# A change to a kernel

A Trainium2 kernel in raw Bass. Each change is traced through the code before it is run; then its result is given, and at the end why.

## The inputs

The reference program's inputs, by name, type and shape:

~~~text
x: float32 [8, 512, 2048]
ctx_4096: float32 [8, 512, 2048]
mask_Bx1x4096_ff1: float32 [8, 1, 2048]
g_xattn: float32 [1]
g_ffn: float32 [1]
L0_xattn_Wq: float32 [256, 512]
L0_xattn_bq: float32 [256]
L0_xattn_Wk: float32 [256, 512]
L0_xattn_bk: float32 [256]
L0_xattn_Wv: float32 [256, 512]
L0_xattn_bv: float32 [256]
L0_xattn_Wo: float32 [512, 256]
L0_xattn_bo: float32 [512]
L0_ffn_router_weight: float32 [64, 2048]
L0_ffn_router_bias: float32 [64]
L0_ffn_expert_bias: float32 [64, 2048]
~~~

## The kernel

This version passes the check below. Parts that the changes do not touch are left out, as marked.

~~~python
from contextlib import ExitStack
import concourse.bass as bass
from concourse import mybir
F32 = mybir.dt.float32
F32R = mybir.dt.float32r
BF16 = mybir.dt.bfloat16
F16 = mybir.dt.float16
ALU = mybir.AluOpType
ACT = mybir.ActivationFunctionType
AX = mybir.AxisListType
NB, D, S = 8, 512, 2048
DT = D // 128
E = 256
H, DH = 8, 32
W = 128
U = 256
NU = S // U
SB = S // 128
NX = 64
EPS = 1e-5
BIG = 1e9
QSCALE = 1.0 / float(DH) ** 0.5
def bf16_parts(v):
    import numpy as np
    parts, rest = [], np.float32(v)
    for _ in range(3):
        bits = np.array([rest], np.float32).view(np.uint32)
        bits = (bits + 0x7FFF + ((bits >> 16) & 1)) & np.uint32(0xFFFF0000)
        p = bits.view(np.float32)[0]
        parts.append(float(p))
        rest = np.float32(rest - p)
    return parts
SLOTS = dict(
    rows=-11.75, z32=-25.75, z_hi=-17, z_lo=-17.5, q=-11, q_ev=-12, k=-9, k_ev=-6.5,
    c_hi=-13.25, c_lo=-10.5, v=-10, v_ev=-6.75, v_gap=-5,
    S=0, top=2.75, split=5.75, MT=7.5, mt_ev=9, ST=13.5, exp=16.25, DEN=18.25, PV=20.75, rc=19, on=21,
    gelu=24, mg=5, ot_hi=25.5, ot_lo=29.25, WO=30, WO_gap=1.5, xt=32, x1=35.25, bn2=39.5,
    h=35.75, hT=39.75, hT_gap=0.25, ht_hi=42.25, ht_lo=44.25, R=49.75,
    norm2=25.25, L=33.5, LT=35.25, c_top=35.75, c_exp=39.25, c_w=41.25, wT=43, wt_hi=43.5, wt_lo=42.5, mix=44.5, m_gap=0.25,
    sx=44.75, sx_gap=1.5, x2=46.5, rl=54.75, rl_gap=1,
    x_1=0.5, x_gap=3.75, bn1=66.75, bn1_gap=1.75, norm1=96.75,
)
G_IDENT, G_MXB = 2, 8
V_SUM, V_PICK, V_ROWS, V_SEL, V_ONES3, V_IDB, V_BQ = 3, 5, 9, 11, 12, 13, 14
V_KEEP, V_SW = 4, 6
def gated_block_kernel(nc, x, ctx, mask, g_x, g_f, wqT, wkT, wvT, woT, bq, bk, bv, bo, wrT, rb, eb, out):
    with ExitStack() as st:
        def sb(name, shape, dt=F32):
            return st.enter_context(nc.sbuf_tensor(name, shape, dt))
        def pb(name):
            return st.enter_context(nc.psum_tensor(name, [128, 512], F32))
        def sem(name):
            return st.enter_context(nc.semaphore("s_" + name))
        def f32(ap):
            return ap.bitcast(F32)
        TU = NB * NU
        TP = 2 * TU
        NC, NV, NRW, NR, NO = 2, 4, 3, 7, 3
        C = SLOTS
        X = [sb(f"X{i}", [128, DT, S]) for i in range(2)]
# ... lines 61 to 67 left out
        eb2 = sb("eb2", [128, S], F32R)
# ... lines 69 to 76 left out
        P = sb("P", [128, 4, 2, 2, W])
        v32 = [sb(f"v32_{i}", [128, E]) for i in range(NV)]
        mx = [sb(f"mx{i}", [128, 4, 4]) for i in range(2)]
        mr = sb("mr", [128, 4, 4])
        mxb = sb("mxb", [128, 4, 8, 4], BF16)
        mxT = [sb(f"mxT{i}", [128, W], BF16) for i in range(2)]
        sel = [sb(f"sel{i}", [128, 4, W], BF16) for i in range(NRW)]
# ... lines 84 to 92 left out
        ident = sb("ident", [128, 128])
# ... lines 94 to 96 left out
        xt = [sb(f"xt{i}", [128, 2, U]) for i in range(2)]
        cst = sb("cst", [128, 24])
        idb = sb("idb", [128, 128], BF16)
        rbb = sb("rbb", [128, NX])
        bnst = sb("bnst", [128, DT, 4, 6])
        mv = sb("mv", [128, DT, 2])
        bn2 = sb("bn2", [128, DT, 4, 6])
        mv2 = sb("mv2", [128, DT, 2])
        ln1 = [sb(f"ln1_{i}", [128, 3, DT]) for i in range(2)]
        ln2 = sb("ln2", [128, 3, DT])
        L = sb("L", [128, D])
        swb = sb("swb", [128, NX])
        dm = sb("dm", [128, DT])
        lg = sb("lg", [128, DT, NX])
        lr = sb("lr", [128, DT, NX])
        ex = sb("ex", [128, DT, NX])
        w2 = sb("w2", [128, DT, 2 * NX])
        t8 = sb("t8", [128, DT, 8])
        sc = sb("sc", [128, DT, 8])
        wt_hi = sb("wt_hi", [128, DT, 128], F32R)
        wt_lo = sb("wt_lo", [128, DT, 128], F32R)
        onef = sb("onef", [128, 128])
        half = sb("half", [128, DT])
        ring = [pb(f"ring{i}") for i in range(NR)]
        PR = pb("PR")
        BQ, BK, TG, TF, BV, BO = 0, 2, 4, 5, 6, 8
        stage = X[1]
        wst = stage[:, 0, :].rearrange("p (k n) -> p k n", k=DT)
        wvst = stage[:, 3, 1024:2048].rearrange("p (k n) -> p k n", k=DT)
        wost = stage[:, 1, 1024:2048].rearrange("p (k n) -> p k n", k=2)
        wrst = stage[:, 3, 0:1024].rearrange("p (k n) -> p k n", k=SB)
        ebst = stage[:, 2, :]
        mT = stage[:, 1, 0:128]
        keep = stage[:, 1, 128:320].bitcast(BF16).rearrange("p (k i) -> p k i", k=3)
        mneg = stage[:, 1, 320:448]
        rows_d = nc.dram_tensor("rows_d", (3, 128, 128), BF16, kind="Internal").ap()
# ... lines 133 to 136 left out
        sm_small, sm_wq, sm_wk, sm_wv, sm_mT, sm_wo = (sem("w_" + n) for n in ("x", "q", "k", "v", "mT", "o"))
        sm_rb, sm_wr, sm_eb, sm_rowsd = (sem("w_" + n) for n in ("rb", "r", "eb", "rows"))
        g_set, v_set, v_w, v_m, a_w, a_tg, pe_set = (sem(n) for n in (
            "g_set", "v_set", "v_w", "v_m", "a_w", "a_tg", "pe_set"))
        x_half = [sem(f"xh{t}") for t in range(DT)]
        x_in = [[sem(f"x{i}_{t}") for t in range(DT)] for i in range(2)]
        cx_in = [sem(f"cx{i}") for i in range(NC)]
        rows_in = [sem(f"rows{i}") for i in range(NRW)]
        mg_in = [sem(f"mg{i}") for i in range(2)]
        out_done = [sem(f"out{t}") for t in range(DT)]
        bn1_v, agg1_v, neg1_v, rstd1_g = (sem(n) for n in ("bn1", "agg1", "neg1", "rstd1"))
        z32_g, zhi_a, zlo_g, qk_pe, q_a, k_v = (sem(n) for n in ("z32", "zhi", "zlo", "qk", "q", "k"))
        cxhi_a, cxlo_g, v_pe, v_a = (sem(n) for n in ("cxhi", "cxlo", "vpe", "v"))
        s_pe, mx_v, part_v, mt_pe, mt_a, st_pe, exp_a, den_pe, pv_pe, rc_v, on_v = (sem(n) for n in (
            "S", "mx", "part", "MT", "mxT", "ST", "exp", "DEN", "PV", "rc", "on"))
        gelu_a, othi_a, otlo_g, wo_pe, xt_v, x1_g = (sem(n) for n in ("gelu", "othi", "otlo", "WO", "xt", "x1"))
        bn2_v, agg2_v, neg2_v, rstd2_g, h_a, ht_pe, hthi_a, htlo_v, r_pe = (sem(n) for n in (
            "bn2", "agg2", "neg2", "rstd2", "h", "hT", "hthi", "htlo", "R"))
        l_a, lt_pe, dm_v, lg_v, t8_v, neg_v, mr_v, sel_v, ex_a, w2_v, ac_v = (sem(n) for n in (
            "L", "LT", "dm", "lg", "t8", "neg", "mr", "sel", "ex", "w2", "ac"))
        wm_v, wT_pe, wthi_a, wtlo_v, mix_pe, sx_a, x2_v = (sem(n) for n in (
            "wm", "wT", "wthi", "wtlo", "mix", "sx", "x2"))
        TICKS = range(-32 * 8, 8 * (128 * (NB + 1) + 96))
        SPLIT = -48
        def due(t, lag, slots=16, count=TU):
            n, r = divmod(t - round(8 * lag), round(8 * slots))
            return (n,) if r == 0 and 0 <= n < count else ()
        def batch(t, lag):
            return due(t, 128 + lag, 128, NB)
        def x_loaded(b, t):
            return x_in[b % 2][t], 16 * (1 + 4 * (b // 2)) if b % 2 == 0 else 16 * 4 * (b // 2 + 1)
        def out_value(b):
            return 16 * 4 * (b + 1)
        block = st.enter_context(nc.Block())
        free = [(-10 ** 6, i, None, 0) for i in range(NR)]
        bank_of = {}
        def take(key, t, held, freed_by, n):
            at, i, last_reader, k = min(free)
            free.remove((at, i, last_reader, k))
            bank_of[key] = i, last_reader, k
            free.append((t + round(8 * held), i, freed_by, n))
        for t in TICKS:
# ... lines 179 to 190 left out
            for u in due(t, C["ST"]):
                for g in range(4):
                    take(("ST", 4 * u + g), t, C["exp"] - C["ST"] + g / 2, exp_a, 4 * u + g + 1)
            for u in due(t, C["DEN"]):
                take(("DEN", u), t, C["rc"] - C["DEN"], rc_v, u + 1)
            for u in due(t, C["PV"]):
                take(("PV", u), t, C["on"] - C["PV"], on_v, u + 1)
            for j in range(2):
                for u in due(t, C["WO"] + C["WO_gap"] * j):
                    take(("WO", 2 * u + j), t, C["xt"] - C["WO"], xt_v, 2 * u + j + 1)
            for a in range(2):
                for u in due(t, C["hT"] + C["hT_gap"] * a):
                    take(("hT", 2 * u + a), t, C["ht_lo"] - C["hT"], htlo_v, 2 * u + a + 1)
            for b in batch(t, C["LT"]):
                take(("LT", b), t, C["c_top"] - C["LT"], dm_v, 2 * b + 2)
            for b in batch(t, C["wT"]):
                take(("wT", b), t, C["wt_lo"] - C["wT"], wtlo_v, b + 1)
            for i in range(16):
                for b in batch(t, C["mix"] + C["m_gap"] * i):
                    take(("mix", b * 16 + i), t, C["x2"] - C["mix"], x2_v, b * 16 + i + 1)
        def bank(kind, n):
            return ring[bank_of[kind, n][0]]
        @block.tensor
        def _(e):
            def keep_on(o, n):
                for _ in range(n):
                    e.matmul(o, wqk_hi[:, 0, 0:128], eb2[:, 0:512], True, True)
            def project(u, kind):
                _, freed, n = bank_of["qk"[kind], u]
                if freed:
                    e.wait_ge(freed, n)
                if u == 0:
                    e.wait_ge(v_w, kind + 1)
                if kind == 0:
                    e.wait_ge(zhi_a, u + 1)
# ... lines 226 to 234 left out
            def v_mm(p):
# ... lines 236 to 238 left out
                if p == 0:
                    e.wait_ge(v_w, 3)
                e.wait_ge(cxhi_a, p + 1)
                e.wait_ge(cxlo_g, p + 1)
# ... lines 243 to 269 left out
            def turn_max(u):
                _, freed, n = bank_of["MT", u]
                if freed:
                    e.wait_ge(freed, n)
                if u == 0:
                    e.wait_ge(v_set, V_IDB)
                if u == TU - 1:
                    keep_on(bank("MT", u)[:], 14)
                e.wait_ge(part_v, 4 * (u + 1))
                e.transpose(bank("MT", u)[:, 0:W // 2].bitcast(BF16), mxb[:].rearrange("p g k w -> p (g k w)"),
                            idb[:]).then_inc(mt_pe, 1)
# ... lines 281 to 304 left out
            def sums(u):
                _, freed, n = bank_of["DEN", u]
                if freed:
                    e.wait_ge(freed, n)
                e.wait_ge(exp_a, 4 * (u + 1))
                for g in range(4):
                    last = e.matmul(bank("DEN", u)[32 * g:32 * g + 32, :], ones32[:], P[:, g, :, :, :].rearrange("p m w i -> p (m w i)"), True, True)
                last.then_inc(den_pe, 1)
# ... lines 313 to 325 left out
            def project_out(u, j):
# ... lines 327 to 329 left out
                if u == 0 and j == 0:
                    e.wait_ge(v_w, 5)
                if j == 0:
                    if u == TU - 1:
# ... lines 334 to 344 left out
            def r_turn(u, a):
                n = 2 * u + a
                _, freed, k = bank_of["hT", n]
                if freed:
                    e.wait_ge(freed, k)
                if a == 0:
                    if u >= TU - 2:
                        keep_on(bank("hT", n)[:], 8 if u == TU - 2 else 16)
                    e.wait_ge(h_a, u + 1)
                for t in range(DT):
                    last = e.transpose(bank("hT", n)[:, t * 128:(t + 1) * 128], hc[u % 2][:, t, a * 128:(a + 1) * 128], ident[:])
                last.then_inc(ht_pe, 1)
            def r_mm(u, a):
                n = 2 * u + a
                b, c = divmod(u, NU)
                if n == 0:
                    e.wait_ge(v_w, 6)
                    e.wait_ge(v_m, V_SW)
                if c == 0 and a == 0 and b:
                    e.wait_ge(l_a, b)
                e.wait_ge(htlo_v, n + 1)
                e.matmul(PR[:], wr2[:, 2 * c + a, :], ht_hi[a][:], c == 0 and a == 0, False)
                e.matmul(PR[:], wr2[:, 2 * c + a, :], ht_lo[a][:], False, c == NU - 1 and a == 1).then_inc(r_pe, 1)
            def c_turn(b):
                _, freed, k = bank_of["LT", b]
                if freed:
                    e.wait_ge(freed, k)
                if b == NB - 1:
                    keep_on(bank("LT", b)[:], 3)
                e.wait_ge(l_a, b + 1)
                for t in range(DT):
                    last = e.matmul(bank("LT", b)[:, t * NX:(t + 1) * NX], L[:, t * 128:(t + 1) * 128], id2[:], True, True)
                last.then_inc(lt_pe, 1)
            def w_turn(b):
                _, freed, k = bank_of["wT", b]
                if freed:
                    e.wait_ge(freed, k)
                if b == NB - 1:
                    keep_on(bank("wT", b)[:], 20)
                e.wait_ge(w2_v, 4 * (b + 1))
                for t in range(DT):
                    last = e.transpose(bank("wT", b)[:, t * 128:(t + 1) * 128], w2[:, t, :], ident[:])
                last.then_inc(wT_pe, 1)
            def mix(b, t, c):
                i = (b * DT + t) * 4 + c
                _, freed, k = bank_of["mix", i]
                if freed:
                    e.wait_ge(freed, k)
                if t == 0 and c == 0:
                    if b == 0:
                        e.wait_ge(v_w, 7)
                    if b == NB - 1:
                        keep_on(bank("mix", i)[:], 5)
                    e.wait_ge(wtlo_v, b + 1)
                cols = slice(c * 512, (c + 1) * 512)
                e.matmul(bank("mix", i)[:], wt_hi[:, t, :], eb2[:, cols], True, False)
                e.matmul(bank("mix", i)[:], wt_lo[:, t, :], eb2[:, cols], False, True).then_inc(mix_pe, 1)
            for t in TICKS:
                if t == SPLIT:
                    e.wait_ge(v_set, V_SUM)
                    e.wait_ge(sm_wr, 16)
                    for k in range(SB):
                        last = e.matmul(PR[:, 0:NX], onef[:], wrst[:, k, :], k == 0, k == SB - 1)
                    last.then_inc(pe_set, 1)
                for u in due(t, C["S"]):
# ... lines 410 to 441 left out
        def _(e):
            def load_ctx(p):
                b, w = divmod(p, S // W)
                if p >= NC:
                    e.wait_ge(cxlo_g, p - NC + 1)
                e.dma_start(cx[p % NC][:], cv[b][:, :, w * W:(w + 1) * W]).then_inc(cx_in[p % NC], 16)
            def load_weight(u):
                b, c = divmod(u, NU)
                if u >= 2:
                    e.wait_ge(xt_v, 2 * (u - 1))
                e.dma_start(mg[u % 2][:], mflat[b:b + 1, c * U:(c + 1) * U].to_broadcast([128, U])).then_inc(mg_in[u % 2], 16)
            def load_rows(u):
                if u >= NRW:
                    e.wait_ge(st_pe, u - NRW + 1)
                elif u == 0:
                    e.wait_ge(sm_rowsd, 16)
                    e.wait_ge(v_set, V_SEL)
                for g in range(4):
                    e.dma_start(sel[u % NRW][32 * g + 12:32 * g + 15, :, :].rearrange("k (m w) i -> k m (w i)", m=2),
                                rows_d[:, 2 * u:2 * u + 2, :].rearrange("k w i -> k (w i)").unsqueeze(1).to_broadcast(
                                    [3, 2, U])).then_inc(rows_in[u % NRW], 16)
            def load_x(b, t, c):
                if b >= 2:
                    e.wait_ge(out_done[t], out_value(b - 2))
                e.dma_start(X[b % 2][:, t, c * 512:(c + 1) * 512],
                            xv[b, t, :, c * 512:(c + 1) * 512]).then_inc(x_in[b % 2][t], 16)
            def store(b, t, c):
                e.wait_ge(x2_v, (b * DT + t) * 4 + c + 1)
                e.dma_start(ov[b, t, :, c * 512:(c + 1) * 512], X[b % 2][:, t, c * 512:(c + 1) * 512]).then_inc(out_done[t], 16)
# ... lines 471 to 481 left out
            e.dma_start(wost, woT.rearrange("(k p) n -> p k n", p=128)).then_inc(sm_wo, 16)
            e.dma_start(rbb[:], rb[None, :].to_broadcast([128, NX])).then_inc(sm_rb, 16)
            e.dma_start(wrst, wrT.rearrange("(k p) n -> p k n", p=128)).then_inc(sm_wr, 16)
            e.dma_start(ebst[0:NX, :], eb).then_inc(sm_eb, 16)
            e.dma_start(ebst[NX:128, :], eb).then_inc(sm_eb, 16)
            for t in TICKS:
                for u in due(t, C["rows"]):
# ... lines 489 to 501 left out
                for i in due(t, C["x_1"], C["x_gap"], 16):
                    if i == 0:
                        e.wait_ge(v_w, 7)
                        e.wait_ge(sm_rowsd, 16)
                        e.wait_ge(v_m, V_SW)
# ... lines 507 to 510 left out
        def _(e):
            def z_high(u):
                if u:
                    e.wait_ge(qk_pe, 2 * u)
                e.wait_ge(z32_g, u + 1)
                e.activation(z_hi[:], z32[:], ACT.Copy).then_inc(zhi_a, 1)
            def q_full(u):
                if u >= 2:
                    e.wait_ge(st_pe, u - 1)
                if u == 0:
                    e.wait_ge(v_set, V_BQ)
                e.wait_ge(qk_pe, 2 * u + 1)
                e.activation(q32[u % 2][:, 0, :], bank("q", u)[:, 0:U], ACT.Identity, bias=cst[:, BQ:BQ + 1])
                e.activation(q32[u % 2][:, 1, :], bank("q", u)[:, U:2 * U], ACT.Identity,
                             bias=cst[:, BQ + 1:BQ + 2]).then_inc(q_a, 1)
            def c_high(p):
                if p:
                    e.wait_ge(v_pe, p)
                e.wait_ge(cx_in[p % NC], 16 * (p // NC + 1))
                e.activation(cx_hi[:], cx[p % NC][:], ACT.Copy).then_inc(cxhi_a, 1)
            def v_full(p):
                if p >= NV and p % 2 == 0:
                    e.wait_ge(pv_pe, (p - NV) // 2 + 1)
                e.wait_ge(v_pe, p + 1)
                e.activation(v32[p % NV][:], bank("v", p)[:, 0:E], ACT.Copy).then_inc(v_a, 1)
            def max_turned(u):
                if u >= 2:
                    e.wait_ge(st_pe, u - 1)
                e.wait_ge(mt_pe, u + 1)
                e.activation(mxT[u % 2][:], bank("MT", u)[:, 0:W // 2].bitcast(BF16), ACT.Copy).then_inc(mt_a, 1)
            def expo(u):
                if u:
                    e.wait_ge(pv_pe, u)
                e.wait_ge(st_pe, u + 1)
                for g in range(4):
                    e.activation(P[:, g, :, :, :].rearrange("p m w i -> p (m w i)"), bank("ST", 4 * u + g)[:], ACT.Exp).then_inc(exp_a, 1)
            def gelu(u):
                e.wait_ge(on_v, u + 1)
                for m in range(2):
                    last = e.activation(o32[u % NO][:, m, :], o32[u % NO][:, m, :], ACT.Gelu, bias=cst[:, BV + m:BV + m + 1])
                last.then_inc(gelu_a, 1)
            def o_high(u):
                if u:
                    e.wait_ge(wo_pe, 2 * u)
                e.wait_ge(gelu_a, u + 1)
                e.activation(ot_hi[:], o32[u % NO][:], ACT.Copy).then_inc(othi_a, 1)
            def r_full(u):
                b, c = divmod(u, NU)
                if u >= 2:
                    e.wait_ge(ht_pe, 2 * (u - 1))
                e.wait_ge(x1_g, 2 * (u + 1))
                for t in range(DT):
                    last = e.activation(hc[u % 2][:, t, :], X[b % 2][:, t, c * U:(c + 1) * U], ACT.Identity,
                                        bias=ln1[b % 2][:, 0, t:t + 1])
                last.then_inc(h_a, 1)
            def r_high(u, a):
                n = 2 * u + a
                if u:
                    e.wait_ge(r_pe, n - 1)
                e.wait_ge(ht_pe, n + 1)
                e.activation(ht_hi[a][:], bank("hT", n)[:], ACT.Copy).then_inc(hthi_a, 1)
            def c_logits(b):
                if b:
                    e.wait_ge(lt_pe, b)
                e.wait_ge(r_pe, 2 * NU * (b + 1))
                e.activation(L[:], PR[:], ACT.Copy).then_inc(l_a, 1)
            def c_exp(b):
                e.wait_ge(neg_v, b + 1)
                for t in range(DT):
                    last = e.activation(ex[:, t, :], lg[:, t, :], ACT.Exp, bias=sc[:, t, 0:1], accum_out=sc[:, t, 1:2])
                last.then_inc(ex_a, 1)
            def w_high(b):
                if b:
                    e.wait_ge(mix_pe, 16 * b)
                e.wait_ge(wT_pe, b + 1)
                e.activation(wt_hi[:], bank("wT", b)[:].rearrange("p (q t) -> p q t", q=DT), ACT.Copy).then_inc(wthi_a, 1)
            def scale_x(b, t):
                if t == 0:
                    e.wait_ge(ac_v, b + 1)
                    e.wait_ge(h_a, NU * (b + 1))
                xs = X[b % 2][:, t, :]
                e.activation(xs, xs, ACT.Identity, bias=sc[:, t, 7:8], scale=sc[:, t, 6:7]).then_inc(sx_a, 1)
            e.dma_start(cst[:, TG:TG + 1], g_x[None, :].to_broadcast([128, 1])).then_inc(sm_small, 16)
            e.dma_start(cst[:, TF:TF + 1], g_f[None, :].to_broadcast([128, 1])).then_inc(sm_small, 16)
            e.dma_start(cst[:, BQ:BQ + 2], bq).then_inc(sm_small, 16)
            e.dma_start(cst[:, BK:BK + 2], bk).then_inc(sm_small, 16)
            e.dma_start(cst[:, BV:BV + 2], bv).then_inc(sm_small, 16)
            e.dma_start(cst[:, BO:BO + 4], bo).then_inc(sm_small, 16)
            e.wait_ge(sm_small, 96)
            e.activation(cst[:, TG:TG + 2], cst[:, TG:TG + 2], ACT.Tanh).then_inc(a_tg, 1)
            e.wait_ge(sm_wq, 16)
            e.activation(wqk_hi[:, :, 0:E], wst[:, :, 0:E], ACT.Copy, scale=QSCALE).then_inc(a_w, 1)
            e.wait_ge(sm_wk, 16)
            e.activation(wqk_hi[:, :, E:2 * E], wst[:, :, E:2 * E], ACT.Copy).then_inc(a_w, 1)
            e.wait_ge(sm_wv, 16)
            e.activation(wv_hi[:], wvst, ACT.Copy).then_inc(a_w, 1)
            for t in TICKS:
                if t == SPLIT:
                    e.wait_ge(v_w, 4)
                    e.activation(wo_hi[:], wost, ACT.Copy).then_inc(a_w, 1)
                    e.wait_ge(sm_wr, 16)
                    e.activation(wr2[:, :, 0:NX], wrst, ACT.Copy).then_inc(a_w, 1)
                    e.wait_ge(sm_eb, 32)
                    e.activation(eb2[:], ebst, ACT.Copy).then_inc(a_w, 1)
                for u in due(t, C["z_hi"]):
                    z_high(u)
                for u in due(t, C["q_ev"]):
                    q_full(u)
                for w in range(2):
                    lag = (8 + C["v_gap"]) * w
                    for u in due(t, lag + C["c_hi"]):
                        c_high(2 * u + w)
                    for u in due(t, lag + C["v_ev"]):
# ... lines 624 to 647 left out
        def _(e):
            def k_full(u):
                if u >= 2:
                    e.wait_ge(st_pe, u - 1)
                e.wait_ge(qk_pe, 2 * u + 2)
                e.tensor_tensor(k32[u % 2][:], bank("k", u)[:].rearrange("p (m i) -> p m i", m=2),
                                cst[:, BK:BK + 2].unsqueeze(2).to_broadcast([128, 2, U]), ALU.add).then_inc(k_v, 1)
            def top(u):
                if u >= 2:
                    e.wait_ge(part_v, 4 * (u - 1))
                e.wait_ge(s_pe, u + 1)
                for g in range(4):
                    e.tensor_reduce(mx[u % 2][:, g, :], bank("S", 4 * u + g)[:].rearrange("p (k j) -> p k j", k=4), AX.X,
                                    ALU.max).then_inc(mx_v, 1)
            def split(u):
# ... lines 663 to 668 left out
                e.wait_ge(part_v, 4 * u + 1)
                e.tensor_tensor(mr[:], mx[u % 2][:], mxb[:, :, 0, :], ALU.subtract).then_inc(part_v, 1)
                e.wait_ge(part_v, 4 * u + 2)
                e.tensor_copy(mxb[:, :, 1, :], mr[:]).then_inc(part_v, 1)
                e.wait_ge(part_v, 4 * u + 3)
                e.tensor_tensor(mxb[:, :, 2, :], mr[:], mxb[:, :, 1, :], ALU.subtract).then_inc(part_v, 1)
            def invert(u):
                if u >= NO:
                    e.wait_ge(otlo_g, u - NO + 1)
                e.wait_ge(den_pe, u + 1)
                e.reciprocal(o32[u % NO][:], bank("DEN", u)[:].rearrange("p (m i) -> p m i", m=2)).then_inc(rc_v, 1)
            def divide(u):
                e.wait_ge(pv_pe, u + 1)
                e.wait_ge(rc_v, u + 1)
                e.tensor_tensor(o32[u % NO][:], bank("PV", u)[:].rearrange("p (m i) -> p m i", m=2), o32[u % NO][:], ALU.mult).then_inc(on_v, 1)
            def weigh_out(u, j):
                n = 2 * u + j
                if n >= 2:
                    e.wait_ge(x1_g, n - 1)
                if j == 0:
                    e.wait_ge(mg_in[u % 2], 16 * (u // 2 + 1))
                e.wait_ge(wo_pe, n + 1)
                for q_ in range(2):
                    t = 2 * j + q_
                    last = e.scalar_tensor_tensor(out=xt[j][:, q_, :], in0=bank("WO", n)[:, q_ * U:(q_ + 1) * U],
                                                  scalar=cst[:, BO + t:BO + t + 1], in1=mg[u % 2][:], op0=ALU.add, op1=ALU.mult)
                last.then_inc(xt_v, 1)
            def stats2(b, r):
                if b and r == 0:
                    e.wait_ge(agg2_v, DT * b)
                e.wait_ge(x1_g, 2 * (b * NU + 2 * r + 2))
                for t in range(DT):
                    e.bn_stats(bn2[:, t, r, :], X[b % 2][:, t, r * 512:(r + 1) * 512]).then_inc(bn2_v, 1)
            def norm2(b):
                e.wait_ge(bn2_v, 16 * (b + 1))
                for t in range(DT):
                    e.bn_aggr(mv2[:, t, :], bn2[:, t, :, :].rearrange("p a c -> p (a c)")).then_inc(agg2_v, 1)
                if b:
                    e.wait_ge(ac_v, b)
                e.wait_ge(agg2_v, DT * (b + 1))
                e.tensor_scalar(ln2[:, 0, :], mv2[:, :, 0], -1.0, None, ALU.mult).then_inc(neg2_v, 1)
                e.tensor_scalar(ln2[:, 1, :], mv2[:, :, 1], EPS, None, ALU.add).then_inc(neg2_v, 1)
                e.wait_ge(neg2_v, 2 * b + 1)
                e.tensor_tensor(dm[:], ln2[:, 0, :], ln1[b % 2][:, 0, :], ALU.subtract).then_inc(dm_v, 1)
            def r_low(u, a):
                n = 2 * u + a
                if u:
                    e.wait_ge(r_pe, n - 1)
                e.wait_ge(hthi_a, n + 1)
                e.tensor_tensor(ht_lo[a][:], bank("hT", n)[:], f32(ht_hi[a][:]), ALU.subtract).then_inc(htlo_v, 1)
            def c_top(b):
                if b == 0:
                    e.wait_ge(sm_rb, 16)
                e.wait_ge(dm_v, 2 * b + 1)
                e.wait_ge(lt_pe, b + 1)
                for t in range(DT):
                    last = e.scalar_tensor_tensor(out=lr[:, t, :], in0=swb[:], scalar=dm[:, t:t + 1],
                                                  in1=bank("LT", b)[:, t * NX:(t + 1) * NX], op0=ALU.mult, op1=ALU.add)
                last.then_inc(dm_v, 1)
                e.wait_ge(dm_v, 2 * b + 2)
                e.wait_ge(rstd2_g, b + 1)
                for t in range(DT):
                    last = e.scalar_tensor_tensor(out=lg[:, t, :], in0=lr[:, t, :], scalar=ln2[:, 2, t:t + 1], in1=rbb[:],
                                                  op0=ALU.mult, op1=ALU.add)
                last.then_inc(lg_v, 1)
                e.wait_ge(lg_v, b + 1)
                for t in range(DT):
                    last = e.max(t8[:, t, :], lg[:, t, :])
                last.then_inc(t8_v, 1)
                if b:
                    e.wait_ge(x2_v, 16 * b)
                e.wait_ge(t8_v, b + 1)
                e.tensor_scalar(sc[:, :, 0:1], t8[:, :, 0:1], -1.0, None, ALU.mult).then_inc(neg_v, 1)
                for t in range(DT):
                    last = e.match_replace(lr[:, t, :], t8[:, t, :], lg[:, t, :], -3.0e38)
                last.then_inc(mr_v, 1)
                e.wait_ge(mr_v, b + 1)
                e.tensor_tensor(lr[:], lr[:], lg[:], ALU.not_equal).then_inc(sel_v, 1)
            def c_weights(b):
                e.wait_ge(ex_a, b + 1)
                e.wait_ge(sel_v, b + 1)
                e.tensor_tensor(ex[:], ex[:], lr[:], ALU.mult).then_inc(wm_v, 1)
                e.reciprocal(sc[:, :, 3:4], sc[:, :, 1:2]).then_inc(wm_v, 1)
                e.wait_ge(wm_v, 6 * b + 2)
                e.tensor_reduce(sc[:, :, 2:3], ex[:], AX.X, ALU.add).then_inc(wm_v, 1)
                e.tensor_scalar(sc[:, :, 4:5], sc[:, :, 3:4], cst[:, TF:TF + 1], None, ALU.mult).then_inc(wm_v, 1)
                if b:
                    e.wait_ge(wT_pe, b)
                e.wait_ge(wm_v, 6 * b + 4)
                for t in range(DT):
                    e.tensor_scalar(w2[:, t, :].rearrange("p (a x) -> p a x", a=2),
                                    ex[:, t, :].unsqueeze(1).to_broadcast([128, 2, NX]),
                                    sc[:, t, 4:5], None, ALU.mult).then_inc(w2_v, 1)
                e.tensor_tensor(sc[:, :, 5:6], sc[:, :, 2:3], sc[:, :, 4:5], ALU.mult).then_inc(wm_v, 1)
                e.wait_ge(wm_v, 6 * b + 5)
                e.tensor_tensor(sc[:, :, 5:6], sc[:, :, 5:6], ln2[:, 2, :].unsqueeze(2), ALU.mult).then_inc(wm_v, 1)
                e.wait_ge(wm_v, 6 * b + 6)
                e.tensor_scalar(sc[:, :, 6:7], sc[:, :, 5:6], 1.0, None, ALU.add)
                e.tensor_tensor(sc[:, :, 7:8], sc[:, :, 5:6], ln2[:, 0, :].unsqueeze(2), ALU.mult).then_inc(ac_v, 1)
            def w_low(b):
                if b:
                    e.wait_ge(mix_pe, 16 * b)
                e.wait_ge(wthi_a, b + 1)
                e.tensor_tensor(wt_lo[:], bank("wT", b)[:].rearrange("p (q t) -> p q t", q=DT), f32(wt_hi[:]),
                                ALU.subtract).then_inc(wtlo_v, 1)
            def add_mix(b, t, c):
                i = (b * DT + t) * 4 + c
                xs = X[b % 2][:, t, c * 512:(c + 1) * 512]
                if c == 0:
                    e.wait_ge(sx_a, b * DT + t + 1)
                e.wait_ge(mix_pe, i + 1)
                e.tensor_tensor(xs, xs, bank("mix", i)[:], ALU.add).then_inc(x2_v, 1)
            def input_stats(b, t, r):
                if b == 0 and r == 0:
                    e.wait_ge(x_half[t], 16)
                if r == (0 if b else 2):
                    if b and t == 0:
                        e.wait_ge(agg1_v, DT * b)
                    xl, k = x_loaded(b, t)
                    e.wait_ge(xl, k)
                e.bn_stats(bnst[:, t, r, :], X[b % 2][:, t, r * 512:(r + 1) * 512]).then_inc(bn1_v, 1)
            def input_norm(b):
                ln = ln1[b % 2]
                e.wait_ge(bn1_v, 16 * (b + 1))
                if b:
                    e.wait_ge(rstd1_g, b)
                if b >= 2:
                    e.wait_ge(dm_v, 2 * (b - 1))
                    e.wait_ge(h_a, NU * (b - 1))
                for t in range(DT):
                    e.bn_aggr(mv[:, t, :], bnst[:, t, :, :].rearrange("p a c -> p (a c)")).then_inc(agg1_v, 1)
                e.wait_ge(agg1_v, DT * (b + 1))
                e.tensor_scalar(ln[:, 0, :], mv[:, :, 0], -1.0, None, ALU.mult).then_inc(neg1_v, 1)
                e.tensor_scalar(ln[:, 1, :], mv[:, :, 1], EPS, None, ALU.add).then_inc(neg1_v, 1)
            e.memset(oneb[:], 1.0).then_inc(v_set, 1)
            e.memset(ones32[:], 1.0).then_inc(v_set, 1)
            e.memset(onef[:], 1.0).then_inc(v_set, 1)
            e.wait_ge(g_set, G_IDENT)
            e.tensor_reduce(pick[:, 0:4], ident[:].rearrange("p (g k w) -> p w g k", g=4, k=8)[:, :, :, 0:3], AX.XY,
                            ALU.add).then_inc(v_set, 1)
            e.tensor_reduce(pick[:, 4:5], ident[:].rearrange("p (g k) -> p g k", g=4)[:, :, 12:15], AX.XY,
                            ALU.add).then_inc(v_set, 1)
            e.wait_ge(v_set, V_PICK)
            for k in range(4):
                e.tensor_scalar(sel[0][:, k, :], oneb[:], pick[:, k:k + 1], -1.0, ALU.mult, ALU.mult).then_inc(v_set, 1)
            e.wait_ge(v_set, V_ROWS)
            for i in range(1, NRW):
                e.tensor_copy(sel[i][:], sel[0][:]).then_inc(v_set, 1)
            e.tensor_scalar(ones3[:], oneb[:], pick[:, 4:5], None, ALU.mult).then_inc(v_set, 1)
            e.tensor_copy(idb[:], ident[:]).then_inc(v_set, 1)
            e.wait_ge(sm_mT, 16)
            e.tensor_scalar(mneg, mT, 0.0, 1.0, ALU.is_gt, ALU.subtract).then_inc(v_m, 1)
            e.wait_ge(v_m, 1)
            for k, part in enumerate(bf16_parts(BIG)):
                e.tensor_scalar(keep[:, k, :], mneg, part, None, ALU.mult).then_inc(v_m, 1)
            for t in range(DT):
                for r in range(4):
# ... lines 826 to 831 left out
            last.then_inc(z32_g, 1)
            e.wait_ge(a_w, 1)
            e.scalar_tensor_tensor(out=wqk_lo[:, :, 0:E], in0=wst[:, :, 0:E], scalar=QSCALE, in1=f32(wqk_hi[:, :, 0:E]),
                                   op0=ALU.mult, op1=ALU.subtract).then_inc(v_w, 1)
            e.wait_ge(zhi_a, 1)
            e.tensor_tensor(z_lo[:], z32[:], f32(z_hi[:]), ALU.subtract).then_inc(zlo_g, 1)
            e.wait_ge(a_w, 2)
            e.tensor_tensor(wqk_lo[:, :, E:2 * E], wst[:, :, E:2 * E], f32(wqk_hi[:, :, E:2 * E]), ALU.subtract).then_inc(v_w, 1)
            e.wait_ge(sm_small, 96)
            e.tensor_scalar(cst[:, BQ:BQ + 2], cst[:, BQ:BQ + 2], QSCALE, None, ALU.mult).then_inc(v_set, 1)
            e.wait_ge(a_w, 3)
            e.tensor_tensor(wv_lo[:], wvst, f32(wv_hi[:]), ALU.subtract).then_inc(v_w, 1)
            for t in TICKS:
                if t == SPLIT:
                    e.wait_ge(sm_wo, 16)
                    e.wait_ge(a_tg, 1)
                    e.tensor_scalar(wost, wost, cst[:, TG:TG + 1], None, ALU.mult).then_inc(v_w, 1)
                    e.wait_ge(a_w, 4)
                    e.tensor_tensor(wo_lo[:], wost, f32(wo_hi[:]), ALU.subtract).then_inc(v_w, 1)
                    e.wait_ge(a_w, 5)
                    e.tensor_tensor(wr2[:, :, NX:2 * NX], wrst, f32(wr2[:, :, 0:NX]), ALU.subtract).then_inc(v_w, 1)
                    e.tensor_scalar(cst[:, BO:BO + 4], cst[:, BO:BO + 4], cst[:, TG:TG + 1], None, ALU.mult).then_inc(v_m, 1)
                    e.wait_ge(pe_set, 1)
                    e.tensor_copy(swb[:], PR[:, 0:NX]).then_inc(v_m, 1)
                    e.wait_ge(a_w, 6)
                    e.tensor_tensor(eb2[NX:128, :], ebst[NX:128, :], f32(eb2[NX:128, :]), ALU.subtract).then_inc(v_w, 1)
                for u in due(t, C["top"]):
                    top(u)
                    if u == TU - 1:
                        split(u)
                for u in due(t, C["split"]):
                    if u < TU - 1:
                        split(u)
                for u in due(t, C["k_ev"]):
                    k_full(u)
# ... lines 867 to 872 left out
                        weigh_out(u, j)
                for u in due(t, C["bn2"]):
                    if u % 2:
                        stats2(u // NU, u % NU // 2)
                for b in batch(t, C["norm2"]):
                    norm2(b)
                for a in range(2):
                    for u in due(t, C["ht_lo"] + C["hT_gap"] * a):
                        r_low(u, a)
                for b in batch(t, C["c_top"]):
                    c_top(b)
                for b in batch(t, C["c_w"]):
                    c_weights(b)
                for b in batch(t, C["wt_lo"]):
                    w_low(b)
                for i in range(16):
                    for b in batch(t, C["x2"] + C["m_gap"] * i):
                        add_mix(b, i // 4, i % 4)
                for i in range(16):
# ... lines 892 to 896 left out
        def _(e):
            def z_full(u):
                b, c = divmod(u, NU)
                ln = ln1[b % 2]
                e.wait_ge(rstd1_g, b + 1)
                e.wait_ge(zlo_g, u)
                for t in range(DT):
                    last = e.tensor_scalar(z32[:, t, :], X[b % 2][:, t, c * U:(c + 1) * U], ln[:, 0, t:t + 1],
                                           ln[:, 2, t:t + 1], ALU.add, ALU.mult)
                last.then_inc(z32_g, 1)
            def z_low(u):
                e.wait_ge(qk_pe, 2 * u)
                e.wait_ge(zhi_a, u + 1)
                e.tensor_tensor(z_lo[:], z32[:], f32(z_hi[:]), ALU.subtract).then_inc(zlo_g, 1)
            def c_low(p):
                if p:
                    e.wait_ge(v_pe, p)
                e.wait_ge(cxhi_a, p + 1)
                e.tensor_tensor(cx_lo[:], cx[p % NC][:], f32(cx_hi[:]), ALU.subtract).then_inc(cxlo_g, 1)
            def add_x(u, j):
                b, c = divmod(u, NU)
                xs = X[b % 2][:, 2 * j:2 * j + 2, c * U:(c + 1) * U]
                e.wait_ge(xt_v, 2 * u + j + 1)
                e.tensor_tensor(xs, xs, xt[j][:], ALU.add).then_inc(x1_g, 1)
            def o_low(u):
                e.wait_ge(othi_a, u + 1)
                e.tensor_tensor(ot_lo[:], o32[u % NO][:], f32(ot_hi[:]), ALU.subtract).then_inc(otlo_g, 1)
            def norm2(b):
                e.wait_ge(neg2_v, 2 * (b + 1))
                e.tensor_tensor(ln2[:, 2, :], ln2[:, 1, :], half[:], ALU.pow).then_inc(rstd2_g, 1)
            def input_norm(b):
                ln = ln1[b % 2]
                e.wait_ge(neg1_v, 2 * (b + 1))
                e.tensor_tensor(ln[:, 2, :], ln[:, 1, :], half[:], ALU.pow).then_inc(rstd1_g, 1)
            e.memset(ident[:], 0.0).then_inc(g_set, 1)
            e.wait_ge(g_set, 1)
            e.affine_select(out=ident[:], in_=ident[:], compare_op=ALU.not_equal, fill=1.0, base=0,
# ... lines 934 to 936 left out
            e.affine_select(out=id2[:], in_=id2[:], compare_op=ALU.not_equal, fill=1.0, base=0,
                            pattern=[[-1, NX]], channel_multiplier=1).then_inc(g_set, 1)
            e.wait_ge(g_set, 4)
            e.affine_select(out=id2[:], in_=id2[:], compare_op=ALU.not_equal, fill=1.0, base=-NX,
                            pattern=[[-1, NX]], channel_multiplier=1).then_inc(g_set, 1)
            e.memset(half[:], -0.5).then_inc(g_set, 1)
            e.memset(mxb[:], 0.0).then_inc(g_set, 1)
# ... lines 944 to 966 left out
def kernel(x, ctx_4096, mask_Bx1x4096_ff1, g_xattn, g_ffn, L0_xattn_Wq, L0_xattn_bq, L0_xattn_Wk, L0_xattn_bk,
# ... lines 968 to 972 left out
    def c(a):
        return np.ascontiguousarray(np.asarray(a))
# ... lines 975 to 983 left out
    args = [nc.dram_tensor("in_" + n, a.shape, mybir.dt.from_np(a.dtype), kind="ExternalInput").ap()
            for n, a in arrays.items()]
    args.append(nc.dram_tensor("out_y", (NB, D, S), F32, kind="ExternalOutput").ap())
# ... lines 987 to 990 left out
~~~

## The check

Each version is built for the chip and then run in the instruction-level simulator with its race detector on. The run must end, and the outputs must be finite and agree with the reference within bounds. A version can fail by a data race, a semaphore race, a deadlock, NaN or inf, wrong values, a read of memory that it has not written, or a refusal by the build. The simulator fills memory that was never written with NaN and refuses most reads of bytes that still belong to an earlier tile. The race detector takes semaphore waits and drains, with what follows from them, as order. Queue order serves between TensorE's matmuls and transposes, except in the row-tile case below; on another engine it does not order a compute instruction's write after an earlier compute instruction's read, whatever the distance. It also counts as data races, when nothing orders them, two engines on one PSUM bank and 32-partition quadrant, reads included; two matmuls from different row tiles of one tiling mode into one bank and quadrant; and two Pool instructions in which different Q7 cores both read or both write the same 16 partitions, the cores being counted from each operand's start partition. A wait on an engine's compute instruction covers its earlier compute instructions. Most reads of SBUF or PSUM bytes last written under another tensor's name are refused, padding included.

## Change 1, to the kernel above

~~~diff
--- before.py
+++ after.py
@@ -36,7 +36,7 @@
     S=0, top=2.75, split=5.75, MT=7.5, mt_ev=9, ST=13.5, exp=16.25, DEN=18.25, PV=20.75, rc=19, on=21,
     gelu=24, mg=5, ot_hi=25.5, ot_lo=29.25, WO=30, WO_gap=1.5, xt=32, x1=35.25, bn2=39.5,
     h=35.75, hT=39.75, hT_gap=0.25, ht_hi=42.25, ht_lo=44.25, R=49.75,
-    norm2=25.25, L=33.5, LT=35.25, c_top=35.75, c_exp=39.25, c_w=41.25, wT=43, wt_hi=43.5, wt_lo=42.5, mix=44.5, m_gap=0.25,
+    norm2=25.25, c_base=34.5, L=33.5, LT=35.25, c_top=35.75, c_exp=39.25, c_w=41.25, wT=43, wt_hi=43.5, wt_lo=42.5, mix=44.5, m_gap=0.25,
     sx=44.75, sx_gap=1.5, x2=46.5, rl=54.75, rl_gap=1,
     x_1=0.5, x_gap=3.75, bn1=66.75, bn1_gap=1.75, norm1=96.75,
 )
@@ -110,13 +110,14 @@
         lg = sb("lg", [128, DT, NX])
         lr = sb("lr", [128, DT, NX])
         ex = sb("ex", [128, DT, NX])
-        w2 = sb("w2", [128, DT, 2 * NX])
+        w2 = sb("w2", [128, DT, 2, NX])
         t8 = sb("t8", [128, DT, 8])
         sc = sb("sc", [128, DT, 8])
         wt_hi = sb("wt_hi", [128, DT, 128], F32R)
         wt_lo = sb("wt_lo", [128, DT, 128], F32R)
         onef = sb("onef", [128, 128])
         half = sb("half", [128, DT])
+        gate = sb("gate", [128, DT])
         ring = [pb(f"ring{i}") for i in range(NR)]
         PR = pb("PR")
         BQ, BK, TG, TF, BV, BO = 0, 2, 4, 5, 6, 8
@@ -152,8 +153,8 @@
         gelu_a, othi_a, otlo_g, wo_pe, xt_v, x1_g = (sem(n) for n in ("gelu", "othi", "otlo", "WO", "xt", "x1"))
         bn2_v, agg2_v, neg2_v, rstd2_g, h_a, ht_pe, hthi_a, htlo_v, r_pe = (sem(n) for n in (
             "bn2", "agg2", "neg2", "rstd2", "h", "hT", "hthi", "htlo", "R"))
-        l_a, lt_pe, dm_v, lg_v, t8_v, neg_v, mr_v, sel_v, ex_a, w2_v, ac_v = (sem(n) for n in (
-            "L", "LT", "dm", "lg", "t8", "neg", "mr", "sel", "ex", "w2", "ac"))
+        l_a, lt_pe, dm_v, base_v, lg_v, t8_v, neg_v, mr_v, sel_v, ex_a, w2_v, ac_v = (sem(n) for n in (
+            "L", "LT", "dm", "base", "lg", "t8", "neg", "mr", "sel", "ex", "w2", "ac"))
         wm_v, wT_pe, wthi_a, wtlo_v, mix_pe, sx_a, x2_v = (sem(n) for n in (
             "wm", "wT", "wthi", "wtlo", "mix", "sx", "x2"))
         TICKS = range(-32 * 8, 8 * (128 * (NB + 1) + 96))
@@ -202,9 +203,9 @@
                 for u in due(t, C["hT"] + C["hT_gap"] * a):
                     take(("hT", 2 * u + a), t, C["ht_lo"] - C["hT"], htlo_v, 2 * u + a + 1)
             for b in batch(t, C["LT"]):
-                take(("LT", b), t, C["c_top"] - C["LT"], dm_v, 2 * b + 2)
+                take(("LT", b), t, C["c_top"] - C["LT"], lg_v, b + 1)
             for b in batch(t, C["wT"]):
-                take(("wT", b), t, C["wt_lo"] - C["wT"], wtlo_v, b + 1)
+                take(("wT", b), t, C["wt_lo"] - C["wT"], wtlo_v, 2 * b + 2)
             for i in range(16):
                 for b in batch(t, C["mix"] + C["m_gap"] * i):
                     take(("mix", b * 16 + i), t, C["x2"] - C["mix"], x2_v, b * 16 + i + 1)
@@ -381,9 +382,9 @@
                     e.wait_ge(freed, k)
                 if b == NB - 1:
                     keep_on(bank("wT", b)[:], 20)
-                e.wait_ge(w2_v, 4 * (b + 1))
-                for t in range(DT):
-                    last = e.transpose(bank("wT", b)[:, t * 128:(t + 1) * 128], w2[:, t, :], ident[:])
+                e.wait_ge(w2_v, b + 1)
+                for t in range(DT):
+                    last = e.transpose(bank("wT", b)[:, t * 128:(t + 1) * 128], w2[:, t, :, :].rearrange("p a x -> p (a x)"), ident[:])
                 last.then_inc(wT_pe, 1)
             def mix(b, t, c):
                 i = (b * DT + t) * 4 + c
@@ -395,7 +396,9 @@
                         e.wait_ge(v_w, 7)
                     if b == NB - 1:
                         keep_on(bank("mix", i)[:], 5)
-                    e.wait_ge(wtlo_v, b + 1)
+                    e.wait_ge(wtlo_v, 2 * b + 1)
+                if t == 2 and c == 0:
+                    e.wait_ge(wtlo_v, 2 * b + 2)
                 cols = slice(c * 512, (c + 1) * 512)
                 e.matmul(bank("mix", i)[:], wt_hi[:, t, :], eb2[:, cols], True, False)
                 e.matmul(bank("mix", i)[:], wt_lo[:, t, :], eb2[:, cols], False, True).then_inc(mix_pe, 1)
@@ -583,7 +586,9 @@
                 if b:
                     e.wait_ge(mix_pe, 16 * b)
                 e.wait_ge(wT_pe, b + 1)
-                e.activation(wt_hi[:], bank("wT", b)[:].rearrange("p (q t) -> p q t", q=DT), ACT.Copy).then_inc(wthi_a, 1)
+                for h in (slice(0, 2), slice(2, 4)):
+                    e.activation(wt_hi[:, h, :], bank("wT", b)[:].rearrange("p (q t) -> p q t", q=DT)[:, h, :],
+                                 ACT.Copy).then_inc(wthi_a, 1)
             def scale_x(b, t):
                 if t == 0:
                     e.wait_ge(ac_v, b + 1)
@@ -611,7 +616,7 @@
                     e.wait_ge(sm_wr, 16)
                     e.activation(wr2[:, :, 0:NX], wrst, ACT.Copy).then_inc(a_w, 1)
                     e.wait_ge(sm_eb, 32)
-                    e.activation(eb2[:], ebst, ACT.Copy).then_inc(a_w, 1)
+                    e.activation(eb2[:], ebst, ACT.Copy, scale=cst[:, TF:TF + 1]).then_inc(a_w, 1)
                 for u in due(t, C["z_hi"]):
                     z_high(u)
                 for u in due(t, C["q_ev"]):
@@ -716,20 +721,25 @@
                     e.wait_ge(r_pe, n - 1)
                 e.wait_ge(hthi_a, n + 1)
                 e.tensor_tensor(ht_lo[a][:], bank("hT", n)[:], f32(ht_hi[a][:]), ALU.subtract).then_inc(htlo_v, 1)
-            def c_top(b):
+            def c_base(b):
                 if b == 0:
                     e.wait_ge(sm_rb, 16)
-                e.wait_ge(dm_v, 2 * b + 1)
+                    e.wait_ge(sm_small, 96)
+                e.wait_ge(dm_v, 3 * b + 1)
+                e.wait_ge(rstd2_g, b + 1)
+                e.tensor_tensor(dm[:], dm[:], ln2[:, 2, :], ALU.mult).then_inc(dm_v, 1)
+                e.tensor_scalar(gate[:], ln2[:, 2, :], cst[:, TF:TF + 1], None, ALU.mult).then_inc(dm_v, 1)
+                e.wait_ge(dm_v, 3 * b + 2)
+                for t in range(DT):
+                    last = e.scalar_tensor_tensor(out=lr[:, t, :], in0=swb[:], scalar=dm[:, t:t + 1], in1=rbb[:],
+                                                  op0=ALU.mult, op1=ALU.add)
+                last.then_inc(base_v, 1)
+            def c_top(b):
+                e.wait_ge(base_v, b + 1)
                 e.wait_ge(lt_pe, b + 1)
                 for t in range(DT):
-                    last = e.scalar_tensor_tensor(out=lr[:, t, :], in0=swb[:], scalar=dm[:, t:t + 1],
-                                                  in1=bank("LT", b)[:, t * NX:(t + 1) * NX], op0=ALU.mult, op1=ALU.add)
-                last.then_inc(dm_v, 1)
-                e.wait_ge(dm_v, 2 * b + 2)
-                e.wait_ge(rstd2_g, b + 1)
-                for t in range(DT):
-                    last = e.scalar_tensor_tensor(out=lg[:, t, :], in0=lr[:, t, :], scalar=ln2[:, 2, t:t + 1], in1=rbb[:],
-                                                  op0=ALU.mult, op1=ALU.add)
+                    last = e.scalar_tensor_tensor(out=lg[:, t, :], in0=bank("LT", b)[:, t * NX:(t + 1) * NX],
+                                                  scalar=ln2[:, 2, t:t + 1], in1=lr[:, t, :], op0=ALU.mult, op1=ALU.add)
                 last.then_inc(lg_v, 1)
                 e.wait_ge(lg_v, b + 1)
                 for t in range(DT):
@@ -746,31 +756,30 @@
                 e.tensor_tensor(lr[:], lr[:], lg[:], ALU.not_equal).then_inc(sel_v, 1)
             def c_weights(b):
                 e.wait_ge(ex_a, b + 1)
+                e.reciprocal(sc[:, :, 3:4], sc[:, :, 1:2]).then_inc(wm_v, 1)
                 e.wait_ge(sel_v, b + 1)
                 e.tensor_tensor(ex[:], ex[:], lr[:], ALU.mult).then_inc(wm_v, 1)
-                e.reciprocal(sc[:, :, 3:4], sc[:, :, 1:2]).then_inc(wm_v, 1)
-                e.wait_ge(wm_v, 6 * b + 2)
-                e.tensor_reduce(sc[:, :, 2:3], ex[:], AX.X, ALU.add).then_inc(wm_v, 1)
-                e.tensor_scalar(sc[:, :, 4:5], sc[:, :, 3:4], cst[:, TF:TF + 1], None, ALU.mult).then_inc(wm_v, 1)
                 if b:
                     e.wait_ge(wT_pe, b)
-                e.wait_ge(wm_v, 6 * b + 4)
-                for t in range(DT):
-                    e.tensor_scalar(w2[:, t, :].rearrange("p (a x) -> p a x", a=2),
-                                    ex[:, t, :].unsqueeze(1).to_broadcast([128, 2, NX]),
-                                    sc[:, t, 4:5], None, ALU.mult).then_inc(w2_v, 1)
-                e.tensor_tensor(sc[:, :, 5:6], sc[:, :, 2:3], sc[:, :, 4:5], ALU.mult).then_inc(wm_v, 1)
-                e.wait_ge(wm_v, 6 * b + 5)
-                e.tensor_tensor(sc[:, :, 5:6], sc[:, :, 5:6], ln2[:, 2, :].unsqueeze(2), ALU.mult).then_inc(wm_v, 1)
-                e.wait_ge(wm_v, 6 * b + 6)
+                e.wait_ge(wm_v, 5 * b + 2)
+                e.tensor_tensor(w2[:], ex[:].unsqueeze(2).to_broadcast([128, DT, 2, NX]),
+                                sc[:, :, 3:4].unsqueeze(3).to_broadcast([128, DT, 2, NX]), ALU.mult).then_inc(w2_v, 1)
+                e.tensor_reduce(sc[:, :, 2:3], ex[:], AX.X, ALU.add).then_inc(wm_v, 1)
+                e.wait_ge(wm_v, 5 * b + 3)
+                e.tensor_tensor(sc[:, :, 5:6], sc[:, :, 2:3], sc[:, :, 3:4], ALU.mult).then_inc(wm_v, 1)
+                e.wait_ge(wm_v, 5 * b + 4)
+                e.wait_ge(dm_v, 3 * b + 3)
+                e.tensor_tensor(sc[:, :, 5:6], sc[:, :, 5:6], gate[:].unsqueeze(2), ALU.mult).then_inc(wm_v, 1)
+                e.wait_ge(wm_v, 5 * b + 5)
                 e.tensor_scalar(sc[:, :, 6:7], sc[:, :, 5:6], 1.0, None, ALU.add)
                 e.tensor_tensor(sc[:, :, 7:8], sc[:, :, 5:6], ln2[:, 0, :].unsqueeze(2), ALU.mult).then_inc(ac_v, 1)
             def w_low(b):
                 if b:
                     e.wait_ge(mix_pe, 16 * b)
-                e.wait_ge(wthi_a, b + 1)
-                e.tensor_tensor(wt_lo[:], bank("wT", b)[:].rearrange("p (q t) -> p q t", q=DT), f32(wt_hi[:]),
-                                ALU.subtract).then_inc(wtlo_v, 1)
+                for i, h in enumerate((slice(0, 2), slice(2, 4))):
+                    e.wait_ge(wthi_a, 2 * b + 1 + i)
+                    e.tensor_tensor(wt_lo[:, h, :], bank("wT", b)[:].rearrange("p (q t) -> p q t", q=DT)[:, h, :],
+                                    f32(wt_hi[:, h, :]), ALU.subtract).then_inc(wtlo_v, 1)
             def add_mix(b, t, c):
                 i = (b * DT + t) * 4 + c
                 xs = X[b % 2][:, t, c * 512:(c + 1) * 512]
@@ -793,7 +802,7 @@
                 if b:
                     e.wait_ge(rstd1_g, b)
                 if b >= 2:
-                    e.wait_ge(dm_v, 2 * (b - 1))
+                    e.wait_ge(dm_v, 3 * (b - 1))
                     e.wait_ge(h_a, NU * (b - 1))
                 for t in range(DT):
                     e.bn_aggr(mv[:, t, :], bnst[:, t, :, :].rearrange("p a c -> p (a c)")).then_inc(agg1_v, 1)
@@ -854,7 +863,8 @@
                     e.wait_ge(pe_set, 1)
                     e.tensor_copy(swb[:], PR[:, 0:NX]).then_inc(v_m, 1)
                     e.wait_ge(a_w, 6)
-                    e.tensor_tensor(eb2[NX:128, :], ebst[NX:128, :], f32(eb2[NX:128, :]), ALU.subtract).then_inc(v_w, 1)
+                    e.scalar_tensor_tensor(out=eb2[NX:128, :], in0=ebst[NX:128, :], scalar=cst[NX:128, TF:TF + 1],
+                                           in1=f32(eb2[NX:128, :]), op0=ALU.mult, op1=ALU.subtract).then_inc(v_w, 1)
                 for u in due(t, C["top"]):
                     top(u)
                     if u == TU - 1:
@@ -879,6 +889,8 @@
                 for a in range(2):
                     for u in due(t, C["ht_lo"] + C["hT_gap"] * a):
                         r_low(u, a)
+                for b in batch(t, C["c_base"]):
+                    c_base(b)
                 for b in batch(t, C["c_top"]):
                     c_top(b)
                 for b in batch(t, C["c_w"]):
~~~

### Trace

1. The hunks, in order.
- SLOTS: new lag `c_base=34.5`.
- `w2` becomes `[128, DT, 2, NX]`, same bytes; new SBUF tensor `gate` `[128, 4]`.
- New semaphore `base_v`.
- `take`: bank LT is freed by `lg_v >= b+1`; bank wT by `wtlo_v >= 2b+2`.
- `w_turn`: waits `w2_v >= b+1`, reads `w2[:, t]` flattened.
- `mix`: waits `wtlo_v >= 2b+1` at t=0, `2b+2` at t=2.
- `w_high`: two ScalarE copies out of bank wT, columns 0:256 and 256:512, each incrementing `wthi_a`.
- Setup on ScalarE: the `eb2` copy gets `scale=cst[:, TF]`.
- New `c_base` writes `dm`, `gate`, `lr`; `c_top` writes `lg` from bank LT and `lr`.
- `c_weights`: reordered, one write of `w2`, five `wm_v` increments, reads `gate`.
- `w_low`: two VectorE reads of bank wT, waiting `wthi_a >= 2b+1+i`.
- `input_norm`: waits `dm_v >= 3(b-1)`.
- Setup on VectorE: the low half of `eb2` gets the factor `cst[64:128, TF]`.
- Vector loop: `c_base` is placed before `c_top`.

2. Do the counts per batch agree with the waits? `dm_v`: one in `norm2`, two in `c_base`, so 3. For b=0 `c_base` waits 1 and 2, `c_weights` waits 3; for b=3, 10, 11, 12; for b=7, 22, 23, 24. `wm_v`: reciprocal, `ex` multiply, reduce, two writes of `sc[:, :, 5:6]`, so 5; waits 5b+2 to 5b+5 give 2..5 for b=0 and 37..40 for b=7. `w2_v` is 1 per batch, `wthi_a` and `wtlo_v` are 2 per batch. Every wait is reachable, and each of these semaphores has one incrementing engine.

3. Does `c_base` hang? At lag 34.5 it follows `norm2` (25.25) on VectorE. It waits `rstd2_g >= b+1`, which the Pool `norm2` raises after `neg2_v >= 2(b+1)`. The Pool loop is left out, so its slot is not traced. The waits in `c_base` do not depend on `c_top` or anything later on VectorE for batch b.

4. Who wrote what `c_base` reads? `dm`: `norm2`, covered by `dm_v >= 3b+1`. `rbb`: `sm_rb >= 16`. `swb`: the setup copy that raises `v_m` to 6; `r_mm` waits `v_m >= V_SW`, and the setup copy precedes many VectorE instructions on which VectorE later waits (for example `bn2_v` in `norm2`), and a wait on an engine's compute instruction covers its earlier compute instructions. `cst[:, TF]` after Tanh: VectorE waited `a_tg >= 1` at SPLIT. All four inputs have an ordered writer.

5. Write after read in `c_base(b)`. `lr` was last read by `ex * lr` of batch b-1 and `gate` by the `sc[:, :, 5:6]` multiply of b-1. `norm2(b)` waits `ac_v >= b`, raised by the last instruction of `c_weights(b-1)`, which covers both. The same wait covers `norm2`'s rewrite of `dm` against the reads in `c_base(b-1)`. In `c_top`, `match_replace` writes `lr` after `lg_v >= b+1`, which covers the read of `lr` as `in1`.

6. Bank LT. Its only reader is the four `scalar_tensor_tensor` instructions of `c_top`, with one PSUM tensor input each, and the last raises `lg_v` to b+1. That is the value now given to `take`. The arithmetic is `LT*rstd + (swb*dm*rstd + rbb)`, equal to the old `(swb*dm + LT)*rstd + rbb`.

7. `c_weights`. `w2` is written after `wT_pe >= b` and `wm_v >= 5b+2`, which covers the reciprocal and the `ex` multiply. The operands have three free dimensions, `[4, 2, 64]`, with step-0 broadcasts, all in SBUF from partition 0. The reduce reads `ex` after the same wait. The factor `cst[:, TF]` leaves `w2` and enters `eb2` and `gate`: `sc5 = sc2 * sc3 * rstd * TF`, as before. `w_turn` reads 128 contiguous columns per t.

8. Is the Tanh result ordered before the new `scale` read on ScalarE? `cst[:, TG:TG + 2]` is written by the Tanh that raises `a_tg`. At SPLIT ScalarE waits `v_w >= 4`. The fourth `v_w` increment is the `wost` multiply, issued after `e.wait_ge(a_tg, 1)`. That chain orders it. The VectorE instruction on `eb2[NX:128, :]` has `in0`, `scalar`, `in1` and `out` all starting at partition 64, and follows `a_w >= 6`. It computes `ebst*TF - hi`, the matching low part.

9. Bank wT. `bank("wT", b)` is one `[128, 512]` fp32 tensor, 2 KiB per partition, so one bank over all four quadrants. For b=0 ScalarE, after `wT_pe >= 1`, issues
`e.activation(wt_hi[:, h, :], bank("wT", b)[:].rearrange(...)[:, h, :], ACT.Copy).then_inc(wthi_a, 1)`
for columns 0:256 (`wthi_a` becomes 1) and then 256:512 (becomes 2). VectorE runs
`e.wait_ge(wthi_a, 2 * b + 1 + i)` and then reads the bank. With i=0 it waits for 1 only and reads columns 0:256.

10. Is ScalarE's second read ordered with VectorE's first read? For "ScalarE first", VectorE would need `wthi_a >= 2`; it has waited for 1. Its other waits before that point are `mix_pe >= 16b` and those of `c_weights(b)` (lag 41.25, before `wt_lo` at 42.5). All refer to work that precedes `w_turn(b)`, since `w_turn` waits on `w2_v`, or to the previous batch. For "VectorE first", ScalarE would need a wait on `wtlo_v` between its two copies; the loop over `h` has no wait at all. So the two reads are unordered: b=0 (waits 1 of 2), b=3 (7 of 8), b=7 (15 of 16). The Trainium skill, page "PSUM — Partial Sum Buffer", states that any two engines on one bank and quadrant collide, a ScalarE read with a VectorE read included, even on disjoint columns. The check counts this pair as a data race. The old code had one copy and a wait for its completion; the split removes that exclusion. The overlap is also the natural timing: VectorE is released exactly as the second copy runs.

11. The rest of this path. With i=1 VectorE waits 2b+2, after both copies. `mix` at t=0,1 reads `wt_hi[:, 0:2]` and `wt_lo[:, 0:2]` after `wtlo_v >= 2b+1`; at t=2,3 after 2b+2. Rewrites wait `mix_pe >= 16b`. The bank is released at `wtlo_v >= 2b+2`, which follows all four reads. SBUF order here is sound.

12. `input_norm(b)` rewrites `ln1[b % 2]`, last read by `norm2(b-2)`, which raises `dm_v` to 3(b-2)+1. The wait for 3(b-1) covers it: b=2 waits 3, b=7 waits 18. `c_base(b-2)` falls at 128(b-1)+34.5 slots; the call site of `input_norm` is left out and is not traced. Growth in SBUF is 16 bytes per partition, and one semaphore is added.

13. Weighing. Counts, values and SBUF order hold on the printed lines, and no printed operand breaks a stated hardware rule. The one fault is in steps 9 and 10: ScalarE's read of columns 256:512 and VectorE's read of columns 0:256 of bank wT are unordered in every batch, first at b=0. The run should stop there with a PSUM bank conflict reported as a data race.

Verdict before the run: it fails with a data race (chance of passing: 4 in 100).

### Result

The version failed with a data race.

~~~text
PsumBankConflict: PSUM bank conflict (core 0): DVE READ(ring0) and the earlier Activation READ(ring0) both use PSUM bank 0, partitions 0-31, and nothing orders them: the earlier instruction is Activation instruction #238 and engine DVE is only synchronized with Activation instructions through #237.
Prior Instruction I-16223 : ACT Activation out=[dt.float32r@wt_hi_set+256:[[512, 128], [1, 256]]] in=[dt.float32@ring0_set+256:[[512, 128], [1, 256]], 0, 1, 0] func=ActivationFunctionType.Copy  update:S[s_wthi]++1
Current Instruction I-19329 : DVE TensorTensor wait:S[s_wthi]>=1 out=[dt.float32r@wt_lo_set:[[512, 128], [1, 256]]] in=[dt.float32@ring0_set:[[512, 128], [1, 256]], dt.float32@wt_hi_set:[[512, 128], [1, 256]]] op=AluOpType.subtract  update:S[s_wtlo]++1
Prior Instruction Traceback:
  File
~~~

## Trying a fix

Step 10 found it: DVE's TensorTensor, released by s_wthi>=1, reads ring0 while Activation #238, the copy from column 256, is unordered with it; DVE is synchronized through #237 only. The second copy must wait for the first subtraction; that keeps both halves. The traceback is cut.

~~~diff
--- before.py
+++ after.py
@@ -587,5 +587,7 @@
                     e.wait_ge(mix_pe, 16 * b)
                 e.wait_ge(wT_pe, b + 1)
-                for h in (slice(0, 2), slice(2, 4)):
+                for i, h in enumerate((slice(0, 2), slice(2, 4))):
+                    if i:
+                        e.wait_ge(wtlo_v, 2 * b + 1)
                     e.activation(wt_hi[:, h, :], bank("wT", b)[:].rearrange("p (q t) -> p q t", q=DT)[:, h, :],
                                  ACT.Copy).then_inc(wthi_a, 1)
~~~

Bank wT is now read in the order copy 0, subtraction 0, copy 1, subtraction 1, each link a semaphore wait. No count or space changes. The new risk is a deadlock, since ScalarE now waits for VectorE inside w_high; but w_low is placed at 42.5, before 43.5, and its first half needs only the first copy. A fault hidden behind the first, in values or on left-out lines, remains possible, though the traced counts and arithmetic speak against it. Chance of passing: 87 in 100.

The patched version passed the check.

The pass confirms that ScalarE's second copy, held for the first subtraction, orders the reads of bank wT; the patched version was not run on a chip. This cures the fault and gives up only the overlap of that copy with that subtraction. "must wait" is too strong: both subtractions could wait for `wthi_a >= 2b+2`. "needs only the first copy" leaves out `mix_pe >= 16b` for b > 0. The call site of `w_high` is left out, so its place at 43.5 rests on the lag `wt_hi` alone; that the patch does not deadlock is shown by the run.

## Why change 1 failed

The deciding rule is that two engines on one PSUM bank and quadrant need an order, reads included and disjoint columns too. It comes from the check and from the Trainium skill, page "PSUM — Partial Sum Buffer". Before the change, one copy and `e.wait_ge(wthi_a, b + 1)` kept the two engines apart.

By that page a run on a chip would likely go wrong too, with status 1004 and wrong data for colliding readers (not run on a chip).

The trace in hindsight. One clause of step 10 does not hold, though its conclusion stands: the waits of `c_weights(b)` on `wm_v` for 5b+3 to 5b+5 refer to VectorE instructions issued after the write of `w2`, so they need not precede `w_turn(b)`. They are VectorE's own work and give no order against ScalarE's second copy. The list of VectorE's other waits in that step also leaves out those of its other calls, such as `top` and `invert`. Step 4 counts four inputs of `c_base` and leaves out a fifth, `ln2[:, 2, :]`, which the wait for `rstd2_g >= b + 1` covers.

Steps 9 and 10 decided it, and step 13 forecast the pair at b=0. The counts of step 2 hold on recount: 3 for `dm_v`, 5 for `wm_v`, 2 each for `wthi_a` and `wtlo_v`. Steps 3 and 12 left the Pool loop and the call site of `input_norm` untraced because those lines are left out; the patched version keeps `c_base` and the `dm_v` waits, so in the simulator neither hangs. The trace named no second fault, and the run of the patched version showed none.

To carry over. When a read of one PSUM bank is split into pieces so that a second engine can start early, check that each access by one engine is ordered against each access by the other to the same quadrant of that bank, by waits in both directions where the pieces alternate. Disjoint columns of one bank and quadrant do not separate the two engines.
